# A change to a kernel

A Trainium2 kernel in raw Bass. Each change is traced through the code before it is run; then its result is given, and at the end why.

## The inputs

From the reference program:

~~~python
kernel_name = 'mk_dlrm_tower_d1_rec_r8_d8a952'
~~~

The reference program's inputs, by name, type and shape:

~~~text
r_dense_features: float32 [512, 128]
ids: int32 [512, 26]
tbl_0: float32 [1250, 128]
tbl_1: float32 [12500, 128]
tbl_2: float32 [12500, 128]
tbl_3: float32 [1000, 128]
tbl_4: float32 [1250, 128]
tbl_5: float32 [1250, 128]
tbl_6: float32 [1250, 128]
tbl_7: float32 [1250, 128]
tbl_8: float32 [125000, 128]
tbl_9: float32 [12500, 128]
tbl_10: float32 [1250, 128]
tbl_11: float32 [1250, 128]
tbl_12: float32 [12500, 128]
tbl_13: float32 [1250, 128]
tbl_14: float32 [12500, 128]
tbl_15: float32 [1000, 128]
tbl_16: float32 [1000, 128]
tbl_17: float32 [12500, 128]
tbl_18: float32 [12500, 128]
tbl_19: float32 [1000, 128]
tbl_20: float32 [12500, 128]
tbl_21: float32 [1250, 128]
tbl_22: float32 [1000, 128]
tbl_23: float32 [1250, 128]
tbl_24: float32 [1250, 128]
tbl_25: float32 [1250, 128]
W_top1: float32 [607, 512]
b_top1: float32 [512]
W_top2: float32 [512, 256]
b_top2: float32 [256]
W_top3: float32 [256, 1]
~~~

## The kernel

This version passes the check below.

~~~python
import numpy as np
import concourse.bass as bass
from concourse import mybir
from contextlib import ExitStack
TABLE_ROWS = [1250, 12500, 12500, 1000, 1250, 1250, 1250, 1250, 125000, 12500, 1250, 1250, 12500, 1250, 12500,
              1000, 1000, 12500, 12500, 1000, 12500, 1250, 1000, 1250, 1250, 1250]
TABLES = len(TABLE_ROWS)
FEATS = TABLES + 1
DIM = 128
BATCH = 512
ROWS = 128
TILES = BATCH // ROWS
H1, H2 = 512, 256
PAIRS = FEATS * (FEATS - 1) // 2
LOOKED_UP = [3, 15, 16, 19, 22, 0, 4, 5, 6]
GATHERED = [n for n in range(TABLES) if n not in LOOKED_UP]
NL, NGA = len(LOOKED_UP), len(GATHERED)
ORDER = [n + 1 for n in LOOKED_UP] + [0] + [n + 1 for n in GATHERED]
DENSE = NL
SHIFTS = FEATS // 2
CHUNKS = 3
CHUNK_F = FEATS // CHUNKS
CHUNK = CHUNK_F * SHIFTS
LP = 125
LP_MAIN = 120
def pair_rows():
    iu, ju = np.triu_indices(FEATS, k=1)
    row = {(int(a), int(b)): n for n, (a, b) in enumerate(zip(iu, ju))}
    rows = []
    for f in range(FEATS):
        for k in range(1, SHIFTS + 1):
            a, b = ORDER[f], ORDER[(f + k) % FEATS]
            rows.append(row[min(a, b), max(a, b)])
    return rows
def build(nc, dense, ids_gather, ids_lookup, tables, w_dense, w_pairs, b1, w2, b2, w3, out):
    fp32 = mybir.dt.float32
    fp32r = mybir.dt.float32r
    i32 = mybir.dt.int32
    ALU = mybir.AluOpType
    ACT = mybir.ActivationFunctionType
    Q = 32
    QUADS = ROWS // Q
    FIRST = DENSE
    GROUP = 4
    GROUPS = [list(range(g, min(g + GROUP, FEATS - 1))) for g in range(FIRST, FEATS - 1, GROUP)] + [[FEATS - 1]]
    NG = len(GROUPS)
    NG_DVE = (NG + 1) // 2
    NG_ACT = NG // 2
    NBUF = 2
    ACT_CHUNKS = 2
    LAG = 1
    AHEAD = 2
    WHERE = {g: min(g - AHEAD + 1, 3) for g in range(AHEAD, NG)}
    K1 = H1 // 128
    WRAPPED = FEATS + SHIFTS
    COUNTS = [TABLE_ROWS[n] // LP for n in LOOKED_UP]
    CMAX = max(COUNTS)
    assert all(c * LP == TABLE_ROWS[n] for c, n in zip(COUNTS, LOOKED_UP))
    ctx = ExitStack()
    with ctx:
        def sb(name, shape, dt=fp32):
            return ctx.enter_context(nc.sbuf_tensor(name, shape, dt))
        def ps(name, shape, dt=fp32):
            return ctx.enter_context(nc.psum_tensor(name, shape, dt))
        def sem(name):
            return ctx.enter_context(nc.semaphore(name))
        identity = sb("identity", [128, 128])
        row_of = {c: sb(f"row_of{c}", [LP, c]) for c in sorted(set(COUNTS))}
        ids_all = sb("ids_all", [ROWS, TILES * NGA], i32)
        ids_now = sb("ids_now", [ROWS, 2, NGA], i32)
        w_dense_2 = sb("w_dense_2", [DIM, 2, H1])
        w_dense_sum = sb("w_dense_sum", [DIM, H1])
        w_pairs_sb = sb("w_pairs_sb", [CHUNK + 1, CHUNKS, H1])
        w2_sb = sb("w2_sb", [128, K1, H2])
        b2_sb = sb("b2_sb", [ROWS, H2])
        w3_sb = sb("w3_sb", [ROWS, H2])
        ids_wide = sb("ids_wide", [LP, NL, BATCH], i32)
        table = [sb(f"table{i}", [LP, COUNTS[i], DIM]) for i in range(NL)]
        table_high = [sb(f"table_high{i}", [LP, CMAX, DIM], fp32r) for i in range(NBUF)]
        table_low = [sb(f"table_low{i}", [LP, CMAX, DIM], fp32r) for i in range(NBUF)]
        one_hot = [sb(f"one_hot{i}", [LP, CMAX, BATCH], fp32r) for i in range(NBUF)]
        distance = sb("distance", [LP, ACT_CHUNKS, BATCH])
        one = sb("one", [LP, 1])
        looked_up = sb("looked_up", [DIM, NL, BATCH])
        rows = sb("rows", [ROWS, FEATS - FIRST, DIM])
        cols = sb("cols", [DIM, FEATS, ROWS])
        inter = sb("inter", [ROWS, WRAPPED * 32])
        packed = sb("packed", [ROWS, PAIRS])
        pairs = sb("pairs", [CHUNK + 1, CHUNKS, ROWS])
        h1_cols = sb("h1_cols", [128, K1, ROWS])
        h2 = sb("h2", [ROWS, H2])
        h2_w3 = sb("h2_w3", [ROWS, H2])
        y = sb("y", [ROWS, 1])
        ps_cols = [ps(f"ps_cols{i}", [DIM, GROUP, ROWS]) for i in range(2)]
        ps_gram = ps("ps_gram", [128, 2, 512])
        bank = [ps(f"bank{i}", [128, 512]) for i in range(4)]
        ps_lookup = bank[0:2]
        ps_h1 = [bank[n][:, 0:ROWS] for n in range(K1)]
        ps_pairs = [bank[K1 - 1][0:CHUNK, 0:ROWS], ps_gram[0:CHUNK, 0, 0:ROWS], ps_gram[0:CHUNK, 1, 0:ROWS]]
        ps_h2 = bank[0][:, 0:H2]
        ids_loaded = sem("ids_loaded")
        ids_copied = sem("ids_copied")
        table_loaded = [sem(f"table_loaded{i}") for i in range(NL)]
        weights_loaded = sem("weights_loaded")
        dense_loaded = sem("dense_loaded")
        group_gathered = [sem(f"group_gathered{g}") for g in range(NG)]
        groups_begun = sem("groups_begun")
        identity_zeroed = sem("identity_zeroed")
        identity_ready = sem("identity_ready")
        row_of_ready = sem("row_of_ready")
        ones_ready = sem("ones_ready")
        gram_pads_ready = sem("gram_pads_ready")
        w_dense_ready = sem("w_dense_ready")
        high_ready = sem("high_ready")
        low_ready = sem("low_ready")
        one_hot_by_dve = sem("one_hot_by_dve")
        one_hots_by_act = sem("one_hots_by_act")
        distance_ready = sem("distance_ready")
        one_ready = sem("one_ready")
        lookup_summed = sem("lookup_summed")
        lookup_copied = sem("lookup_copied")
        group_transposed = sem("group_transposed")
        cols_ready_dve = sem("cols_ready_dve")
        cols_ready_act = sem("cols_ready_act")
        looked_up_in_cols = sem("looked_up_in_cols")
        dense_multiplied = sem("dense_multiplied")
        gram_ready = sem("gram_ready")
        inter_ready = sem("inter_ready")
        packed_ready = sem("packed_ready")
        pairs_transposed = sem("pairs_transposed")
        pairs_ready = sem("pairs_ready")
        h1_summed = sem("h1_summed")
        h1_ready = sem("h1_ready")
        h2_summed = sem("h2_summed")
        h2_biased = sem("h2_biased")
        y_ready = sem("y_ready")
        y_free = sem("y_free")
        out_stored = sem("out_stored")
        inter_at = inter[:, 0:1]
        def inter_pairs(c):
            return bass.AP(inter_at.tensor, inter_at.offset + 32 + 33 * CHUNK_F * c,
                           [list(inter_at.ap[0]), [33, CHUNK_F], [32, SHIFTS]])
        block = ctx.enter_context(nc.Block())
        @block.sync
        def _(sp):
            sp.dma_start(ids_all[:, :], ids_gather).then_inc(ids_loaded, 16)
            for i in range(NL):
                c = COUNTS[i]
                sp.dma_start(ids_wide[:, i, :], ids_lookup[i:i + 1, :].to_broadcast([LP, BATCH]))\
                  .then_inc(table_loaded[i], 16)
                sp.dma_start(table[i][0:LP_MAIN, :, :],
                             tables[LOOKED_UP[i]][0:c * LP_MAIN, :].rearrange("(p c) d -> p c d", c=c))\
                  .then_inc(table_loaded[i], 16)
                sp.dma_start(table[i][LP_MAIN:LP, :, :],
                             tables[LOOKED_UP[i]][c * LP_MAIN:, :].rearrange("(p c) d -> p c d", c=c))\
                  .then_inc(table_loaded[i], 16)
                if i == 0:
                    sp.dma_start(rows[:, 0, :], dense[0:ROWS, :]).then_inc(dense_loaded, 16)
            sp.dma_start(w_dense_2[:, :, :], w_dense.rearrange("(a p) n -> p a n", a=2)).then_inc(weights_loaded, 16)
            sp.dma_start(w_pairs_sb[0:CHUNK, :, :],
                         w_pairs.rearrange("(c p) n -> p c n", c=CHUNKS)).then_inc(weights_loaded, 16)
            sp.dma_start(w_pairs_sb[CHUNK:CHUNK + 1, CHUNKS - 1, :],
                         b1.rearrange("(a n) -> a n", a=1)).then_inc(weights_loaded, 16)
            sp.dma_start(w2_sb[:, :, :], w2.rearrange("(c p) n -> p c n", c=K1)).then_inc(weights_loaded, 16)
            sp.dma_start(b2_sb[:, :], b2.rearrange("(a n) -> a n", a=1).to_broadcast([ROWS, H2]))\
              .then_inc(weights_loaded, 16)
            sp.dma_start(w3_sb[:, :], w3.rearrange("n a -> a n").to_broadcast([ROWS, H2]))\
              .then_inc(weights_loaded, 16)
            sp.sem_inc(y_free, 1)
            sp.wait_ge(group_transposed, NG + 1)
            sp.dma_start(rows[:, 0, :], dense[ROWS:2 * ROWS, :]).then_inc(dense_loaded, 16)
            with sp.Fori(0, TILES - 2) as t:
                sp.wait_ge(group_transposed, NG * (t + 2) + 1)
                sp.dma_start(rows[:, 0, :], dense[bass.ds((t + 2) * ROWS, ROWS), :]).then_inc(dense_loaded, 16)
                sp.wait_ge(y_ready, t + 1)
                sp.dma_start(out[bass.ds(t * ROWS, ROWS), :], y[:, :]).then_inc(out_stored, 16)
                sp.wait_ge(out_stored, 16 * (t + 1))
                sp.sem_inc(y_free, 1)
            for t in (TILES - 2, TILES - 1):
                sp.wait_ge(y_ready, t + 1)
                sp.dma_start(out[t * ROWS:(t + 1) * ROWS, :], y[:, :]).then_inc(out_stored, 16)
                sp.wait_ge(out_stored, 16 * (t + 1))
                sp.sem_inc(y_free, 1)
        @block.gpsimd
        def _(pool):
            nc.gpsimd.memset(identity[:, :], 0.0).then_inc(identity_zeroed, 1)
            pool.wait_ge(identity_zeroed, 1)
            nc.gpsimd.affine_select(out=identity[:, :], in_=identity[:, :], compare_op=ALU.not_equal, fill=1.0,
                                    base=0, pattern=[[-1, 128]], channel_multiplier=1).then_inc(identity_ready, 1)
            for c, t in row_of.items():
                nc.gpsimd.iota(t[:, :], pattern=[[1, c]], base=0, channel_multiplier=c,
                               allow_small_or_imprecise_dtypes=True).then_inc(row_of_ready, 1)
            pool.wait_ge(ids_loaded, 16)
            with pool.Fori(0, TILES // 2) as turn:
                for half in range(2):
                    t = turn * 2 + half
                    nc.gpsimd.tensor_copy(ids_now[:, half, :], ids_all[:, bass.ds(t * NGA, NGA)])\
                      .then_inc(ids_copied, 1)
                    pool.wait_ge(ids_copied, t + 1)
                    pool.sem_inc(groups_begun, 1)
                    for g, feats in enumerate(GROUPS):
                        pool.wait_ge(group_transposed, NG * t + g + 1)
                        pool.sem_inc(groups_begun, 1)
                        for f in feats:
                            if f == DENSE:
                                continue
                            n = f - DENSE - 1
                            nc.gpsimd.indirect_dma_start(
                                out=rows[:, f - FIRST, :], out_offset=None, in_=tables[GATHERED[n]][:, :],
                                in_offset=bass.IndirectOffsetOnAxis(ap=ids_now[:, half, n:n + 1], axis=0),
                            ).then_inc(group_gathered[g], 16)
        @block.tensor
        def _(pe):
            def look_up(i):
                pe.wait_ge(high_ready, i + 1)
                pe.wait_ge(low_ready, i + 1)
                if i >= 2:
                    pe.wait_ge(lookup_copied, i - 1)
                for c in range(COUNTS[i]):
                    if c < COUNTS[i] - ACT_CHUNKS:
                        pe.wait_ge(one_hot_by_dve, sum(COUNTS[:i]) - i * ACT_CHUNKS + c + 1)
                    else:
                        pe.wait_ge(one_hots_by_act, i + 1)
                    for part in (table_high, table_low):
                        last = nc.tensor.matmul(ps_lookup[i % 2][:, :], part[i % NBUF][:, c, :], one_hot[i % NBUF][:, c, :],
                                                start=c == 0 and part is table_high,
                                                stop=c == COUNTS[i] - 1 and part is table_low)
                last.then_inc(lookup_summed, 1)
            def transpose_group(g, t):
                feats = GROUPS[g]
                if g == 0:
                    pe.wait_ge(dense_loaded, 16 * (t + 1))
                    pe.wait_ge(group_gathered[g], 16 * (len(feats) - 1) * (t + 1))
                else:
                    pe.wait_ge(group_gathered[g], 16 * len(feats) * (t + 1))
                copied, to_tile = ((cols_ready_dve, NG_DVE), (cols_ready_act, NG_ACT))[g % 2]
                if g >= 2 or not isinstance(t, int):
                    pe.wait_ge(copied, to_tile * t + g // 2)
                for i, f in enumerate(feats):
                    last = nc.tensor.transpose(ps_cols[g % 2][:, i, :], rows[:, f - FIRST, :], identity[:, :])
                last.then_inc(group_transposed, 1)
            def gram(t):
                pe.wait_ge(cols_ready_dve, NG_DVE * (t + 1))
                pe.wait_ge(cols_ready_act, NG_ACT * (t + 1))
                pe.wait_ge(looked_up_in_cols, t + 1)
                for q in range(Q):
                    at = q % (Q // 2) * FEATS
                    for j in range(QUADS):
                        p = Q * j + q
                        last = nc.tensor.matmul(ps_gram[32 * j:32 * j + FEATS, q // (Q // 2), at:at + FEATS],
                                                cols[:, :, p], cols[:, :, p], start=True, stop=True,
                                                tile_position=(0, 32 * j))
                last.then_inc(gram_ready, 1)
            def layers(t, fill):
                def transpose_pairs(c):
                    pe.wait_ge(packed_ready, CHUNKS * t + c + 1)
                    nc.tensor.transpose(ps_pairs[c], packed[:, CHUNK * c:CHUNK * (c + 1)],
                                        identity[:, :]).then_inc(pairs_transposed, 1)
                def layer1_dense(n):
                    return nc.tensor.matmul(ps_h1[n], w_dense_sum[:, 128 * n:128 * (n + 1)], cols[:, DENSE, :],
                                            start=True, stop=False)
                def layer1(c, n):
                    k = CHUNK + (c == CHUNKS - 1)
                    return nc.tensor.matmul(ps_h1[n], w_pairs_sb[0:k, c, 128 * n:128 * (n + 1)], pairs[0:k, c, :],
                                            start=False, stop=c == CHUNKS - 1)
                for n in range(K1 - 1):
                    layer1_dense(n)
                transpose_pairs(0)
                pe.wait_ge(pairs_ready, CHUNKS * t + 1)
                layer1_dense(K1 - 1).then_inc(dense_multiplied, 1)
                for n in range(K1):
                    layer1(0, n)
                    if n == 0:
                        transpose_pairs(1)
                        transpose_pairs(2)
                fill(1)
                for c in range(1, CHUNKS):
                    pe.wait_ge(pairs_ready, CHUNKS * t + c + 1)
                    for n in range(K1):
                        last = layer1(c, n)
                        if c == CHUNKS - 1:
                            last.then_inc(h1_summed, 1)
                fill(2)
                for n in range(K1):
                    pe.wait_ge(h1_ready, K1 * t + n + 1)
                    last = nc.tensor.matmul(ps_h2, h1_cols[:, n, :], w2_sb[:, n, :], start=n == 0, stop=n == K1 - 1)
                last.then_inc(h2_summed, 1)
                fill(3)
            pe.wait_ge(identity_ready, 1)
            pe.sem_inc(group_transposed, NG)
            for n in range(max(NG + LAG, NL)):
                if n < NL:
                    look_up(n)
                if 0 <= n - LAG < NG:
                    transpose_group(n - LAG, 0)
            pe.wait_ge(gram_pads_ready, 1)
            pe.wait_ge(w_dense_ready, 1)
            pe.wait_ge(lookup_copied, NL)
            with pe.Fori(0, TILES - 1) as t:
                for g in range(AHEAD):
                    transpose_group(g, t + 1)
                gram(t)
                layers(t, lambda n: [transpose_group(g, t + 1) for g in WHERE if WHERE[g] == n])
            gram(TILES - 1)
            layers(TILES - 1, lambda n: None)
        @block.scalar
        def _(act):
            def copy_group(g, t):
                act.wait_ge(group_transposed, NG * (t + 1) + g + 1)
                nc.scalar.activation(cols[:, GROUPS[g][0]:GROUPS[g][-1] + 1, :],
                                     ps_cols[1][:, 0:len(GROUPS[g]), :], ACT.Copy).then_inc(cols_ready_act, 1)
            def copy_lookup(i):
                act.wait_ge(lookup_summed, i + 1)
                nc.scalar.activation(looked_up[:, i, :], ps_lookup[i % 2][:, :], ACT.Copy).then_inc(lookup_copied, 1)
            def one_hots_by_distance(i):
                first = COUNTS[i] - ACT_CHUNKS
                if i:
                    act.wait_ge(one_hots_by_act, i)
                for n in range(ACT_CHUNKS):
                    nc.scalar.activation(distance[:, n, :], ids_wide[:, i, :], ACT.Square, scale=-1.0,
                                         bias=row_of[COUNTS[i]][:, first + n:first + n + 1])\
                      .then_inc(distance_ready, 1)
                act.wait_ge(distance_ready, (i + 1) * ACT_CHUNKS)
                nc.scalar.activation(one_hot[i % NBUF][:, first:COUNTS[i], :], distance[:, :, :], ACT.Relu, scale=-1.0,
                                     bias=one[:, :]).then_inc(one_hots_by_act, 1)
            def place_looked_up(t):
                at = t * ROWS
                src = looked_up[:, :, bass.ds(at, ROWS)] if not isinstance(t, int) else looked_up[:, :, at:at + ROWS]
                nc.scalar.activation(cols[:, 0:NL, :], src, ACT.Copy).then_inc(looked_up_in_cols, 1)
            def layers(t, fill):
                def pack(c):
                    act.wait_ge(inter_ready, 2 * t + (1 if c == 0 else 2))
                    nc.scalar.activation(packed[:, CHUNK * c:CHUNK * (c + 1)].rearrange("p (f k) -> p f k", k=SHIFTS),
                                         inter_pairs(c), ACT.Copy).then_inc(packed_ready, 1)
                def copy_pairs(c):
                    act.wait_ge(pairs_transposed, CHUNKS * t + c + 1)
                    nc.scalar.activation(pairs[0:CHUNK, c, :], ps_pairs[c], ACT.Copy).then_inc(pairs_ready, 1)
                pack(0)
                copy_pairs(0)
                pack(1)
                pack(2)
                copy_pairs(1)
                copy_pairs(2)
                fill(1)
                for n in range(K1):
                    act.wait_ge(h1_summed, K1 * t + n + 1)
                    nc.scalar.activation(h1_cols[:, n, :], ps_h1[n], ACT.Relu).then_inc(h1_ready, 1)
                fill(2)
                fill(3)
            act.wait_ge(row_of_ready, len(row_of))
            act.wait_ge(one_ready, 1)
            for n in range(max(NG + LAG, NL) + 2):
                if n < NL:
                    act.wait_ge(table_loaded[n], 48)
                    if n >= NBUF:
                        act.wait_ge(lookup_summed, n - NBUF + 1)
                    nc.scalar.activation(table_high[n % NBUF][:, 0:COUNTS[n], :], table[n][:, :, :], ACT.Copy)\
                      .then_inc(high_ready, 1)
                if 0 <= n - 2 < NL:
                    copy_lookup(n - 2)
                if n < NL:
                    one_hots_by_distance(n)
                g = n - 2 - LAG
                if 0 <= g < NG and g % 2 == 1:
                    copy_group(g, 0)
            act.wait_ge(lookup_copied, NL)
            place_looked_up(0)
            act.wait_ge(ones_ready, 1)
            with act.Fori(0, TILES - 1) as t:
                act.wait_ge(gram_ready, t + 1)
                copy_group(1, t + 1)
                layers(t, lambda n: [copy_group(g, t + 1) for g in WHERE if WHERE[g] == n and g % 2 == 1]
                       + ([place_looked_up(t + 1)] if n == 1 else []))
            layers(TILES - 1, lambda n: None)
        @block.vector
        def _(dve):
            def copy_group(g, t):
                dve.wait_ge(group_transposed, NG * (t + 1) + g + 1)
                nc.vector.tensor_copy(cols[:, GROUPS[g][0]:GROUPS[g][-1] + 1, :],
                                      ps_cols[0][:, 0:len(GROUPS[g]), :]).then_inc(cols_ready_dve, 1)
            def prepare_lookup(i):
                c = COUNTS[i]
                dve.wait_ge(table_loaded[i], 48)
                if i >= NBUF:
                    dve.wait_ge(lookup_summed, i - NBUF + 1)
                for n in range(c - ACT_CHUNKS):
                    nc.vector.tensor_scalar(one_hot[i % NBUF][:, n, :], ids_wide[:, i, :], row_of[c][:, n:n + 1], None,
                                            ALU.is_equal).then_inc(one_hot_by_dve, 1)
                    if n == 0:
                        dve.wait_ge(high_ready, i + 1)
                        nc.vector.tensor_tensor(table_low[i % NBUF][:, 0:c, :], table[i][:, :, :],
                                                table_high[i % NBUF][:, 0:c, :].bitcast(fp32), ALU.subtract)\
                          .then_inc(low_ready, 1)
            def to_pairs(t):
                dve.wait_ge(gram_ready, t + 1)
                grams = ps_gram[:, :, 0:Q // 2 * FEATS].rearrange("p h (q m) -> p m h q", m=FEATS)
                for m, at in ((FEATS, 0), (SHIFTS, FEATS)):
                    nc.vector.transpose(inter[:, 32 * at:32 * (at + m)].rearrange("p (m h f) -> p m h f", h=2, f=Q // 2),
                                        grams[:, 0:m, :, :]).then_inc(inter_ready, 1)
            def finish(t):
                dve.wait_ge(h2_summed, t + 1)
                nc.vector.tensor_tensor(h2[:, :], ps_h2, b2_sb[:, :], ALU.add).then_inc(h2_biased, 1)
                dve.wait_ge(h2_biased, t + 1)
                dve.wait_ge(y_free, t + 1)
                nc.vector.scalar_tensor_tensor(out=h2_w3[:, :], in0=h2[:, :], scalar=0.0, in1=w3_sb[:, :],
                                               op0=ALU.max, op1=ALU.mult, accum_out=y[:, :]).then_inc(y_ready, 1)
            nc.vector.memset(one[:, :], 1.0).then_inc(one_ready, 1)
            nc.vector.memset(ps_gram[:, :, :], 0.0).then_inc(gram_pads_ready, 1)
            nc.vector.memset(pairs[:, :, :], 1.0).then_inc(ones_ready, 1)
            dve.wait_ge(row_of_ready, len(row_of))
            for n in range(max(NG + LAG, NL) + 2):
                if n < NL:
                    prepare_lookup(n)
                g = n - 2 - LAG
                if 0 <= g < NG and g % 2 == 0:
                    copy_group(g, 0)
            dve.wait_ge(weights_loaded, 6 * 16)
            nc.vector.tensor_tensor(w_dense_sum[:, :], w_dense_2[:, 0, :], w_dense_2[:, 1, :], ALU.add)\
              .then_inc(w_dense_ready, 1)
            with dve.Fori(0, TILES - 1) as t:
                to_pairs(t)
                for h in range(4):
                    if h == 3:
                        finish(t)
                    if h == 0:
                        dve.wait_ge(dense_multiplied, t + 1)
                        copy_group(0, t + 1)
                    for g in WHERE:
                        if WHERE[g] == h and g % 2 == 0:
                            copy_group(g, t + 1)
            to_pairs(TILES - 1)
            finish(TILES - 1)
def kernel(**inputs):
    import concourse.bacc as bacc
    from concourse.bass_utils import run_bass_kernel_spmd
    nc = bacc.Bacc("TRN2", target_bir_lowering=False, num_devices=1)
    w1 = np.asarray(inputs["W_top1"])
    ids = np.asarray(inputs["ids"])
    laid_out = {
        "dense": inputs["r_dense_features"],
        "ids_gather": ids[:, GATHERED].reshape(TILES, ROWS, NGA).transpose(1, 0, 2).reshape(ROWS, TILES * NGA),
        "ids_lookup": ids[:, LOOKED_UP].T,
        **{f"tbl_{n}": inputs[f"tbl_{n}"] for n in range(TABLES)},
        "w_dense": np.concatenate([w1[:DIM], w1[DIM + PAIRS:]], axis=0),
        "w_pairs": w1[DIM:DIM + PAIRS][pair_rows()],
        "b1": inputs["b_top1"], "w2": inputs["W_top2"], "b2": inputs["b_top2"], "w3": inputs["W_top3"],
    }
    arrays, aps = {}, {}
    for name, a in laid_out.items():
        a = np.ascontiguousarray(a)
        arrays[f"in_{name}"] = a
        aps[name] = nc.dram_tensor(f"in_{name}", a.shape, mybir.dt.from_np(a.dtype), kind="ExternalInput").ap()
    out = nc.dram_tensor("out_y", (BATCH, 1), mybir.dt.float32, kind="ExternalOutput").ap()
    build(nc, aps["dense"], aps["ids_gather"], aps["ids_lookup"], [aps[f"tbl_{n}"] for n in range(TABLES)],
          aps["w_dense"], aps["w_pairs"], aps["b1"], aps["w2"], aps["b2"], aps["w3"], out)
    r = run_bass_kernel_spmd(nc, [arrays], core_ids=[0])
    return r.results[0]["out_y"]
~~~

## The check

Each version is built for the chip and then run in the instruction-level simulator with its race detector on. The run must end, and the outputs must be finite and agree with the reference within bounds. A version can fail by a data race, a semaphore race, a deadlock, NaN or inf, wrong values, a read of memory that it has not written, or a refusal by the build. The simulator fills memory that was never written with NaN and refuses most reads of bytes that still belong to an earlier tile.

## Change 1, to the kernel above

~~~diff
--- before.py
+++ after.py
@@ -15,8 +15,11 @@
 LOOKED_UP = [3, 15, 16, 19, 22, 0, 4, 5, 6]
 GATHERED = [n for n in range(TABLES) if n not in LOOKED_UP]
 NL, NGA = len(LOOKED_UP), len(GATHERED)
-ORDER = [n + 1 for n in LOOKED_UP] + [0] + [n + 1 for n in GATHERED]
-DENSE = NL
+GROUP = 4
+DENSE_GROUP = 3
+DENSE = NL + GROUP * DENSE_GROUP
+ORDER = [n + 1 for n in LOOKED_UP + GATHERED]
+ORDER.insert(DENSE, 0)
 SHIFTS = FEATS // 2
 CHUNKS = 3
 CHUNK_F = FEATS // CHUNKS
@@ -40,17 +43,17 @@
     ACT = mybir.ActivationFunctionType
     Q = 32
     QUADS = ROWS // Q
-    FIRST = DENSE
-    GROUP = 4
+    FIRST = NL
     GROUPS = [list(range(g, min(g + GROUP, FEATS - 1))) for g in range(FIRST, FEATS - 1, GROUP)] + [[FEATS - 1]]
     NG = len(GROUPS)
-    NG_DVE = (NG + 1) // 2
-    NG_ACT = NG // 2
+    BY_ACT, BY_DVE = [0, 1, 4], [2, 3, 5]
+    assert sorted(BY_ACT + BY_DVE) == list(range(NG)) and DENSE_GROUP in BY_DVE
     NBUF = 2
     ACT_CHUNKS = 2
     LAG = 1
     AHEAD = 2
-    WHERE = {g: min(g - AHEAD + 1, 3) for g in range(AHEAD, NG)}
+    WHERE = {2: 0, 3: 1, 4: 2, 5: 4}
+    WHERE_LAST = {2: 3, 3: 4, 4: 4, 5: 4}
     K1 = H1 // 128
     WRAPPED = FEATS + SHIFTS
     COUNTS = [TABLE_ROWS[n] // LP for n in LOOKED_UP]
@@ -120,8 +123,8 @@
         lookup_summed = sem("lookup_summed")
         lookup_copied = sem("lookup_copied")
         group_transposed = sem("group_transposed")
-        cols_ready_dve = sem("cols_ready_dve")
-        cols_ready_act = sem("cols_ready_act")
+        cols_by_dve = sem("cols_by_dve")
+        cols_by_act = sem("cols_by_act")
         looked_up_in_cols = sem("looked_up_in_cols")
         dense_multiplied = sem("dense_multiplied")
         gram_ready = sem("gram_ready")
@@ -155,7 +158,7 @@
                              tables[LOOKED_UP[i]][c * LP_MAIN:, :].rearrange("(p c) d -> p c d", c=c))\
                   .then_inc(table_loaded[i], 16)
                 if i == 0:
-                    sp.dma_start(rows[:, 0, :], dense[0:ROWS, :]).then_inc(dense_loaded, 16)
+                    sp.dma_start(rows[:, DENSE - FIRST, :], dense[0:ROWS, :]).then_inc(dense_loaded, 16)
             sp.dma_start(w_dense_2[:, :, :], w_dense.rearrange("(a p) n -> p a n", a=2)).then_inc(weights_loaded, 16)
             sp.dma_start(w_pairs_sb[0:CHUNK, :, :],
                          w_pairs.rearrange("(c p) n -> p c n", c=CHUNKS)).then_inc(weights_loaded, 16)
@@ -167,11 +170,11 @@
             sp.dma_start(w3_sb[:, :], w3.rearrange("n a -> a n").to_broadcast([ROWS, H2]))\
               .then_inc(weights_loaded, 16)
             sp.sem_inc(y_free, 1)
-            sp.wait_ge(group_transposed, NG + 1)
-            sp.dma_start(rows[:, 0, :], dense[ROWS:2 * ROWS, :]).then_inc(dense_loaded, 16)
+            sp.wait_ge(group_transposed, NG + DENSE_GROUP + 1)
+            sp.dma_start(rows[:, DENSE - FIRST, :], dense[ROWS:2 * ROWS, :]).then_inc(dense_loaded, 16)
             with sp.Fori(0, TILES - 2) as t:
-                sp.wait_ge(group_transposed, NG * (t + 2) + 1)
-                sp.dma_start(rows[:, 0, :], dense[bass.ds((t + 2) * ROWS, ROWS), :]).then_inc(dense_loaded, 16)
+                sp.wait_ge(group_transposed, NG * (t + 2) + DENSE_GROUP + 1)
+                sp.dma_start(rows[:, DENSE - FIRST, :], dense[bass.ds((t + 2) * ROWS, ROWS), :]).then_inc(dense_loaded, 16)
                 sp.wait_ge(y_ready, t + 1)
                 sp.dma_start(out[bass.ds(t * ROWS, ROWS), :], y[:, :]).then_inc(out_stored, 16)
                 sp.wait_ge(out_stored, 16 * (t + 1))
@@ -204,7 +207,7 @@
                         for f in feats:
                             if f == DENSE:
                                 continue
-                            n = f - DENSE - 1
+                            n = f - FIRST - (f > DENSE)
                             nc.gpsimd.indirect_dma_start(
                                 out=rows[:, f - FIRST, :], out_offset=None, in_=tables[GATHERED[n]][:, :],
                                 in_offset=bass.IndirectOffsetOnAxis(ap=ids_now[:, half, n:n + 1], axis=0),
@@ -228,20 +231,21 @@
                 last.then_inc(lookup_summed, 1)
             def transpose_group(g, t):
                 feats = GROUPS[g]
-                if g == 0:
+                if g == DENSE_GROUP:
                     pe.wait_ge(dense_loaded, 16 * (t + 1))
                     pe.wait_ge(group_gathered[g], 16 * (len(feats) - 1) * (t + 1))
                 else:
                     pe.wait_ge(group_gathered[g], 16 * len(feats) * (t + 1))
-                copied, to_tile = ((cols_ready_dve, NG_DVE), (cols_ready_act, NG_ACT))[g % 2]
-                if g >= 2 or not isinstance(t, int):
-                    pe.wait_ge(copied, to_tile * t + g // 2)
+                if g >= 2 or not isinstance(t, int) or t > 0:
+                    before, tile = (g - 2, t) if g >= 2 else (max(x for x in range(NG) if x % 2 == g), t - 1)
+                    copied, groups = (cols_by_act, BY_ACT) if before in BY_ACT else (cols_by_dve, BY_DVE)
+                    pe.wait_ge(copied, len(groups) * tile + groups.index(before) + 1)
                 for i, f in enumerate(feats):
                     last = nc.tensor.transpose(ps_cols[g % 2][:, i, :], rows[:, f - FIRST, :], identity[:, :])
                 last.then_inc(group_transposed, 1)
             def gram(t):
-                pe.wait_ge(cols_ready_dve, NG_DVE * (t + 1))
-                pe.wait_ge(cols_ready_act, NG_ACT * (t + 1))
+                pe.wait_ge(cols_by_dve, len(BY_DVE) * (t + 1))
+                pe.wait_ge(cols_by_act, len(BY_ACT) * (t + 1))
                 pe.wait_ge(looked_up_in_cols, t + 1)
                 for q in range(Q):
                     at = q % (Q // 2) * FEATS
@@ -263,9 +267,12 @@
                     k = CHUNK + (c == CHUNKS - 1)
                     return nc.tensor.matmul(ps_h1[n], w_pairs_sb[0:k, c, 128 * n:128 * (n + 1)], pairs[0:k, c, :],
                                             start=False, stop=c == CHUNKS - 1)
+                pe.wait_ge(h2_biased, t + 1)
                 for n in range(K1 - 1):
                     layer1_dense(n)
+                fill(0)
                 transpose_pairs(0)
+                fill(1)
                 pe.wait_ge(pairs_ready, CHUNKS * t + 1)
                 layer1_dense(K1 - 1).then_inc(dense_multiplied, 1)
                 for n in range(K1):
@@ -273,34 +280,37 @@
                     if n == 0:
                         transpose_pairs(1)
                         transpose_pairs(2)
-                fill(1)
                 for c in range(1, CHUNKS):
                     pe.wait_ge(pairs_ready, CHUNKS * t + c + 1)
                     for n in range(K1):
                         last = layer1(c, n)
                         if c == CHUNKS - 1:
                             last.then_inc(h1_summed, 1)
-                fill(2)
+                    if c == 1:
+                        fill(2)
+                fill(3)
                 for n in range(K1):
                     pe.wait_ge(h1_ready, K1 * t + n + 1)
                     last = nc.tensor.matmul(ps_h2, h1_cols[:, n, :], w2_sb[:, n, :], start=n == 0, stop=n == K1 - 1)
                 last.then_inc(h2_summed, 1)
-                fill(3)
+                fill(4)
             pe.wait_ge(identity_ready, 1)
             pe.sem_inc(group_transposed, NG)
-            for n in range(max(NG + LAG, NL)):
+            for n in range(max(NG + AHEAD + LAG, NL)):
                 if n < NL:
                     look_up(n)
-                if 0 <= n - LAG < NG:
-                    transpose_group(n - LAG, 0)
+                if 0 <= n - LAG < NG + AHEAD:
+                    transpose_group((n - LAG) % NG, (n - LAG) // NG)
             pe.wait_ge(gram_pads_ready, 1)
             pe.wait_ge(w_dense_ready, 1)
             pe.wait_ge(lookup_copied, NL)
-            with pe.Fori(0, TILES - 1) as t:
-                for g in range(AHEAD):
-                    transpose_group(g, t + 1)
+            with pe.Fori(0, TILES - 2) as t:
                 gram(t)
                 layers(t, lambda n: [transpose_group(g, t + 1) for g in WHERE if WHERE[g] == n])
+                for g in range(AHEAD):
+                    transpose_group(g, t + 2)
+            gram(TILES - 2)
+            layers(TILES - 2, lambda n: [transpose_group(g, TILES - 1) for g in WHERE_LAST if WHERE_LAST[g] == n])
             gram(TILES - 1)
             layers(TILES - 1, lambda n: None)
         @block.scalar
@@ -308,7 +318,7 @@
             def copy_group(g, t):
                 act.wait_ge(group_transposed, NG * (t + 1) + g + 1)
                 nc.scalar.activation(cols[:, GROUPS[g][0]:GROUPS[g][-1] + 1, :],
-                                     ps_cols[1][:, 0:len(GROUPS[g]), :], ACT.Copy).then_inc(cols_ready_act, 1)
+                                     ps_cols[1][:, 0:len(GROUPS[g]), :], ACT.Copy).then_inc(cols_by_act, 1)
             def copy_lookup(i):
                 act.wait_ge(lookup_summed, i + 1)
                 nc.scalar.activation(looked_up[:, i, :], ps_lookup[i % 2][:, :], ACT.Copy).then_inc(lookup_copied, 1)
@@ -335,18 +345,20 @@
                 def copy_pairs(c):
                     act.wait_ge(pairs_transposed, CHUNKS * t + c + 1)
                     nc.scalar.activation(pairs[0:CHUNK, c, :], ps_pairs[c], ACT.Copy).then_inc(pairs_ready, 1)
+                fill(0)
                 pack(0)
                 copy_pairs(0)
+                fill(1)
                 pack(1)
                 pack(2)
                 copy_pairs(1)
                 copy_pairs(2)
-                fill(1)
+                fill(2)
                 for n in range(K1):
                     act.wait_ge(h1_summed, K1 * t + n + 1)
                     nc.scalar.activation(h1_cols[:, n, :], ps_h1[n], ACT.Relu).then_inc(h1_ready, 1)
-                fill(2)
                 fill(3)
+                fill(4)
             act.wait_ge(row_of_ready, len(row_of))
             act.wait_ge(one_ready, 1)
             for n in range(max(NG + LAG, NL) + 2):
@@ -361,23 +373,33 @@
                 if n < NL:
                     one_hots_by_distance(n)
                 g = n - 2 - LAG
-                if 0 <= g < NG and g % 2 == 1:
+                if g in BY_ACT:
                     copy_group(g, 0)
             act.wait_ge(lookup_copied, NL)
             place_looked_up(0)
             act.wait_ge(ones_ready, 1)
-            with act.Fori(0, TILES - 1) as t:
+            def next_tile(t, where):
                 act.wait_ge(gram_ready, t + 1)
-                copy_group(1, t + 1)
-                layers(t, lambda n: [copy_group(g, t + 1) for g in WHERE if WHERE[g] == n and g % 2 == 1]
-                       + ([place_looked_up(t + 1)] if n == 1 else []))
+                for g in range(AHEAD):
+                    if g in BY_ACT:
+                        copy_group(g, t + 1)
+                def fill(n):
+                    if n == 2:
+                        place_looked_up(t + 1)
+                    for g in BY_ACT:
+                        if g >= AHEAD and where[g] == n:
+                            copy_group(g, t + 1)
+                layers(t, fill)
+            with act.Fori(0, TILES - 2) as t:
+                next_tile(t, WHERE)
+            next_tile(TILES - 2, WHERE_LAST)
             layers(TILES - 1, lambda n: None)
         @block.vector
         def _(dve):
             def copy_group(g, t):
                 dve.wait_ge(group_transposed, NG * (t + 1) + g + 1)
                 nc.vector.tensor_copy(cols[:, GROUPS[g][0]:GROUPS[g][-1] + 1, :],
-                                      ps_cols[0][:, 0:len(GROUPS[g]), :]).then_inc(cols_ready_dve, 1)
+                                      ps_cols[0][:, 0:len(GROUPS[g]), :]).then_inc(cols_by_dve, 1)
             def prepare_lookup(i):
                 c = COUNTS[i]
                 dve.wait_ge(table_loaded[i], 48)
@@ -400,10 +422,11 @@
             def finish(t):
                 dve.wait_ge(h2_summed, t + 1)
                 nc.vector.tensor_tensor(h2[:, :], ps_h2, b2_sb[:, :], ALU.add).then_inc(h2_biased, 1)
-                dve.wait_ge(h2_biased, t + 1)
+                dve.wait_ge(h2_biased, t + 2)
                 dve.wait_ge(y_free, t + 1)
                 nc.vector.scalar_tensor_tensor(out=h2_w3[:, :], in0=h2[:, :], scalar=0.0, in1=w3_sb[:, :],
                                                op0=ALU.max, op1=ALU.mult, accum_out=y[:, :]).then_inc(y_ready, 1)
+            dve.sem_inc(h2_biased, 1)
             nc.vector.memset(one[:, :], 1.0).then_inc(one_ready, 1)
             nc.vector.memset(ps_gram[:, :, :], 0.0).then_inc(gram_pads_ready, 1)
             nc.vector.memset(pairs[:, :, :], 1.0).then_inc(ones_ready, 1)
@@ -412,22 +435,24 @@
                 if n < NL:
                     prepare_lookup(n)
                 g = n - 2 - LAG
-                if 0 <= g < NG and g % 2 == 0:
+                if g in BY_DVE:
                     copy_group(g, 0)
             dve.wait_ge(weights_loaded, 6 * 16)
             nc.vector.tensor_tensor(w_dense_sum[:, :], w_dense_2[:, 0, :], w_dense_2[:, 1, :], ALU.add)\
               .then_inc(w_dense_ready, 1)
-            with dve.Fori(0, TILES - 1) as t:
+            def tile(t, where):
                 to_pairs(t)
-                for h in range(4):
-                    if h == 3:
+                for n in range(5):
+                    if n == 4:
                         finish(t)
-                    if h == 0:
-                        dve.wait_ge(dense_multiplied, t + 1)
-                        copy_group(0, t + 1)
-                    for g in WHERE:
-                        if WHERE[g] == h and g % 2 == 0:
+                    for g in BY_DVE:
+                        if where[g] == n:
+                            if g == DENSE_GROUP:
+                                dve.wait_ge(dense_multiplied, t + 1)
                             copy_group(g, t + 1)
+            with dve.Fori(0, TILES - 2) as t:
+                tile(t, WHERE)
+            tile(TILES - 2, WHERE_LAST)
             to_pairs(TILES - 1)
             finish(TILES - 1)
 def kernel(**inputs):
~~~

### Trace

1. Hunks in order.
- Header: `GROUP`, `DENSE_GROUP = 3`, `DENSE = 21`; `ORDER` puts the dense row at 21.
- Groups: `FIRST = 9`, `BY_ACT = [0, 1, 4]`, `BY_DVE = [2, 3, 5]`, new `WHERE` and `WHERE_LAST`. This decides which engine copies each group.
- Semaphores renamed to `cols_by_dve`, `cols_by_act`.
- Sync: the dense row goes to `rows[:, 12, :]`, with waits shifted by `DENSE_GROUP`.
- Pool: index `n = f - FIRST - (f > DENSE)`.
- PE: `transpose_group` waits, `gram` waits, an `h2_biased` wait, moved fills, two extra prologue transposes, a peeled tile.
- ACT: `copy_group` semaphore, fills, `next_tile`.
- DVE: `copy_group` semaphore, extra `h2_biased` increment, `tile`.

2. Shapes. `GROUPS` is [9..12], [13..16], [17..20], [21..24], [25], [26], so `NG = 6`. `DENSE = 21` is the first entry of group 3. The assert holds. `NG` was also 6 before, so no semaphore array changes length.

3. Gather index. f=9 gives n=0; f=20 gives 11; f=22 gives 22-9-1=12; f=26 gives 16. There are 17 tables in `GATHERED` and `ids_now` has 17 columns. `ORDER.insert(21, 0)` leaves ORDER[22] as `GATHERED[12] + 1`. The mapping agrees.

4. Dense reload. `sp.wait_ge(group_transposed, NG + DENSE_GROUP + 1)` is 10. The bias is 6 and group 3 of tile 0 is the fourth transpose, so 10 means `rows[:, 12, :]` has been read. In the loop, 6*(t+2)+4 is the same place for tile t+1. Closed.

5. Which PSUM buffer does each group use? The writer is `nc.tensor.transpose(ps_cols[g % 2][:, i, :], ...)`: groups 0, 2, 4 in `ps_cols[0]`, groups 1, 3, 5 in `ps_cols[1]`. The ACT reader is still `ps_cols[1][:, 0:len(GROUPS[g]), :]`, and the DVE reader is still `ps_cols[0][:, 0:len(GROUPS[g]), :]`. Formerly ACT took odd groups and DVE even ones, so constants sufficed. Now ACT takes 0, 1, 4 and DVE 2, 3, 5. So ACT reads the wrong buffer for groups 0 and 4, and DVE for groups 3 and 5.

6. First trip of that fault, tile 0. PE: n=0 `look_up(0)`; n=1 `look_up(1)`, transpose of group 0 into `ps_cols[0]`, `group_transposed` 7; n=2 `look_up(2)`, transpose of group 1 into `ps_cols[1]`, `group_transposed` 8. ACT at n=3: g=0, `copy_group(0, 0)` waits `NG * 1 + 0 + 1 = 7` and reads all four slots of `ps_cols[1]`. Is that read ordered with group 1's write of the same bank? Earlier ACT waits at n=3 are `lookup_summed` >= 2, from `look_up(1)`, and its own `distance_ready`; none reaches 8. In the other direction, `transpose_group(1, 0)` waits only `group_gathered[1]`, because `g >= 2 or not isinstance(t, int) or t > 0` is false. `look_up(2)` before it needs only ACT's work of n=2. Nothing orders the two accesses. They share a bank and all quadrants, and the Trainium skill's PSUM page says that a TensorE write beside a ScalarE read on one bank and quadrant is a collision.

7. Which side does the read fall on? If ACT is early, `ps_cols[1]` has never been written. If PE is early, ACT copies group 1's columns into group 0's place. After seeing 7, ACT has at n=3 a 1024-element table copy, a lookup copy, two squares and a Relu; PE has 16 matmuls and four gathers to await. The timing does not settle, but the pair is unordered either way.

8. The same fault later. Group 3 is written to `ps_cols[1]` after `cols_by_act` >= 2. DVE copies group 3 waiting 6+3+1=10 but reads `ps_cols[0]`. Group 4 is transposed into `ps_cols[0]` after only `before = 2`, `cols_by_dve` >= 1. So PE's write of group 4 is unordered with DVE's read for group 3: a second race in tile 0. ACT's copy of group 4 waits 11 and reads `ps_cols[1]`, where group 5's transpose needs only `cols_by_dve` >= 2. A third pair.

9. Would the release waits themselves be right? g=0, t=1: before = 4, `BY_ACT.index(4)` = 2, wait 3*0+2+1 = 3. g=1, t=1: before = 5, `cols_by_dve` >= 3. g=5: before = 3, index 1, `cols_by_dve` >= 3t+2. They name the intended copier consistently; they do not protect the buffer actually read.

10. Hang check, middle trip t=1. After `gram`, ACT copies groups 0 and 1, already transposed. PE `fill(0)` transposes 2 after group 0's copy; `fill(1)` transposes 3 after group 1's. `dense_multiplied` follows on PE, which DVE awaits before copying 3. Group 4 at `fill(2)` needs DVE's copy of 2, done at n=0. Group 5 at `fill(4)` comes after `h2_summed`, matching DVE's `finish` at n=4. Groups 0 and 1 of t+2 need copies of 4 and 5. No cycle appears.

11. Last peeled trip t=2, `WHERE_LAST`: group 2 at 3, then 3, 4, 5 at 4. PE issues 3, 4, 5 after `h2_summed`; DVE runs `finish` and then copies 3 and 5, ACT copies 4 at the same place. DVE's group 2 copy at n=3 needs PE's `fill(3)`, ahead of the layer 2 matmuls. Ends.

12. `h2_biased`. `dve.sem_inc(h2_biased, 1)` gives 1, so `pe.wait_ge(h2_biased, t + 1)` passes for t=0 and for t=1 needs the first bias add, which frees bank 0 where `ps_h2` and `ps_h1[0]` meet. `finish` waits t+2 for its own add. All increments come from DVE in order.

13. Weighing. The sequencing and indexing hold, but `copy_group` keeps fixed `ps_cols[1]` and `ps_cols[0]` under a new assignment of groups. The earliest consequence is ACT's read of `ps_cols[1]` for group 0, unordered with PE's transpose of group 1. Unordered access exists on every schedule; a read of unwritten PSUM occurs only if ACT is first. Wrong values would follow were neither caught. The forecast is a data race on `ps_cols`, with unwritten data or NaN as the lesser possibility.

Verdict before the run: it fails with a data race (chance of passing: 3 in 100).

### Result

The version read memory that it had not written, or went out of bounds.

~~~text
RuntimeError: Attempt to read data for psum tensor ps_cols1 (id: 2) accessed memory that's uninitialized
~~~

## Trying a fix

Steps 5 to 7 found it: the message's `ps_cols1` is `ps_cols[1]`, read by ACT for group 0 before any write. Both `copy_group` readers need the writer's index `g % 2`; the DVE line holds the same slip for groups 3 and 5.

~~~diff
--- before.py
+++ after.py
@@ -319,5 +319,5 @@
                 act.wait_ge(group_transposed, NG * (t + 1) + g + 1)
                 nc.scalar.activation(cols[:, GROUPS[g][0]:GROUPS[g][-1] + 1, :],
-                                     ps_cols[1][:, 0:len(GROUPS[g]), :], ACT.Copy).then_inc(cols_by_act, 1)
+                                     ps_cols[g % 2][:, 0:len(GROUPS[g]), :], ACT.Copy).then_inc(cols_by_act, 1)
             def copy_lookup(i):
                 act.wait_ge(lookup_summed, i + 1)
@@ -400,5 +400,5 @@
                 dve.wait_ge(group_transposed, NG * (t + 1) + g + 1)
                 nc.vector.tensor_copy(cols[:, GROUPS[g][0]:GROUPS[g][-1] + 1, :],
-                                      ps_cols[0][:, 0:len(GROUPS[g]), :]).then_inc(cols_by_dve, 1)
+                                      ps_cols[g % 2][:, 0:len(GROUPS[g]), :]).then_inc(cols_by_dve, 1)
             def prepare_lookup(i):
                 c = COUNTS[i]
~~~

Each copy now reads the buffer its `group_transposed` wait covers, and `transpose_group` reuses that buffer only after the copier of `before` has counted. The patch adds no space and no semaphore. The remaining risk is a fault in the moved fills or the peeled tile that the early stop hid; the waits for `dense_multiplied`, `h2_biased` and both `cols_by` counts appear consistent, so a pass is likely. Chance of passing: 92 in 100.

The patched version passed the check.

The pass confirms that the moved fills, the release waits and the peeled tile run clean once each copy follows the writer's index; the patched version was not run on a chip. The patch cures the fault, adds no wait and gives up no part of the change. The DVE hunk was not tested alone. The read fails while any of the four slots of `ps_cols[1]` is unwritten. Changing only the writer in `transpose_group` to the copier's buffer would not be enough. Groups 0 and 1 would then share `ps_cols[1]`, and PE transposes both for the next tile before a `gram` that ACT awaits before it copies either, so the `before` waits and the order of the transposes and copies would have to change too.

## Why change 1 failed

A copy must read the buffer that holds its group, and its waits must cover that write. That follows from the code, and the check refuses such a copy's read before the first write. In the first kernel ACT copied only odd groups and DVE only even ones, so the fixed buffers matched `ps_cols[g % 2]`. A chip would be harmed (not run): by the code, `cols` receives stale data or group 1's columns for group 0.

The trace in hindsight. Steps 5 and 6 reached the cause; step 13 ranked its symptoms wrongly. Its "Unordered access exists on every schedule" is true of the code, but from it the step made the race the forecast and kept unwritten data as "the lesser possibility", though step 7 had left the order open: "The timing does not settle". The unstated assumption was that the race report would precede the read failure.

The printed code shows otherwise for an early ACT. Group 1 is the first writer of `ps_cols[1]`, and its transposes wait for `look_up(2)` and four more gathers, while ACT's copy of group 0 itself waits only for 7, and none of ACT's earlier waits covers group 1's transposes. On that schedule the read is refused before the second access of the race takes place.

Step 6's "needs only ACT's work of n=2" omits DVE's `low_ready` and `one_hot_by_dve`, and its list of ACT's waits at n=3 omits `table_loaded[3]` and ACT's own `one_hots_by_act`; none of them orders the pair. Step 7's "After seeing 7" is false: in ACT's program the table copy, the lookup copy, the two squares and the Relu of n=3 all come before the wait for 7, and the read of `ps_cols[1]` follows that wait at once.

The further races of step 8 are real in the code (not run), and the patched version has none of them. Step 8 missed another: DVE reads `ps_cols[0]` for group 5, while of the two copy counts tile 1's group 0 waits only for `cols_by_act`. The pass bears out the conclusions of steps 9 to 12 on the release waits, the fills and `h2_biased`.

To carry over. When a change reassigns work between engines, check every buffer index that had been a constant because of the old assignment. If the misdirected read can precede that buffer's first write, and the timing is open, do not rank an unwritten-memory failure below a race report.
